# A change to a kernel

A Trainium2 kernel in raw Bass. Each change is traced through the code before it is run; then its result is given, and at the end why.

## The inputs

From the reference program:

~~~python
kernel_name = 'mk_xattn_seq_d2_seqx_r8_a01c1d'
~~~

The reference program's inputs, by name, type and shape:

~~~text
x: float32 [2, 512, 128]
ctx_768: float32 [2, 154, 96]
L0_xattn_Wq: float32 [128, 128]
L0_xattn_bq: float32 [128]
L0_xattn_Wk: float32 [96, 128]
L0_xattn_bk: float32 [128]
L0_xattn_Wv: float32 [96, 128]
L0_xattn_bv: float32 [128]
L0_xattn_Wo: float32 [128, 128]
L0_xattn_bo: float32 [128]
L0_xattn_ln_g: float32 [128]
L0_xattn_ln_b: float32 [128]
L0_xattn_W1: float32 [128, 512]
L0_xattn_b1: float32 [512]
L0_xattn_W2: float32 [512, 128]
L0_xattn_b2: float32 [128]
L1_xattn_Wq1: float32 [128, 1024]
L1_xattn_Wk1: float32 [128, 1024]
L1_xattn_Wv1: float32 [128, 1024]
L1_xattn_Wo1: float32 [1024, 128]
L1_xattn_bo1: float32 [128]
L1_xattn_Wq2: float32 [128, 1024]
L1_xattn_Wk2: float32 [96, 1024]
L1_xattn_Wv2: float32 [96, 1024]
L1_xattn_Wo2: float32 [1024, 128]
L1_xattn_bo2: float32 [128]
L1_xattn_Wp: float32 [128, 1024]
L1_xattn_bp: float32 [1024]
L1_xattn_Wf: float32 [512, 128]
L1_xattn_bf: float32 [128]
L1_xattn_g1: float32 [128]
L1_xattn_b1: float32 [128]
L1_xattn_g2: float32 [128]
L1_xattn_b2: float32 [128]
L1_xattn_g3: float32 [128]
L1_xattn_b3: float32 [128]
~~~

## The kernel

This version passes the check below. Parts that the changes do not touch are left out, as marked.

~~~python
from contextlib import ExitStack
import concourse.bass as bass
from concourse import mybir
P = 128
D = 128
B = 2
N = 512
NT = B * N // P
TB = N // P
C = 96
S = 154
SC = S // 2
H = 16
HD0 = D // H
HD = 64
# ... lines 16 to 18 left out
NPAIR = B * H // 2
PAIRS = H // 2
NQUAD = B * 4
# ... lines 22 to 25 left out
AX = mybir.AxisListType.X
COL = dict(bq0=0, bk0=4, nq0=8, nk0=9, ln_g=10, ln_b=11, b1=12, g1=16, c1=17, g2=18, c2=19, g3=20, c3=21, bp=22)
NCOL = 30
ROW = dict(bv0=0, bo0=1, b20=2, bo1=3, bo2=4, bf=5)
def build(nc, a, out):
    ctx = ExitStack()
    with ctx:
        def sb(name, shape, dt=F32):
            return ctx.enter_context(nc.sbuf_tensor(name, shape, dt))
        def sem(name):
            return ctx.enter_context(nc.semaphore(name))
        cols = sb("cols", [P, NCOL])
        rows = sb("rows", [P, len(ROW), D])
        ident = sb("ident", [P, P])
        ones = sb("ones", [P, HD])
        ctxT = sb("ctxT", [C, B * S])
        X = sb("X", [P, NT, D])
        O = sb("O", [P, NT, D])
        XC = sb("XC", [P, NT, D])
        xnT = sb("xnT", [P, B * N])
        Wq = sb("Wq", [D, INNER])
        Wk = sb("Wk", [D, INNER])
        Wv = sb("Wv", [D, INNER])
        Wo = sb("Wo", [P, PAIRS, D])
        w1 = sb("w1", [D, FF])
# ... lines 51 to 63 stand in the diff
        rstd = sb("rstd", [P, TB, 1])
        pvs = sb("pvs", [P, N])
        work = sb("work", [P, 2, N])
        lnv = sb("lnv", [P, TB, 1])
# ... lines 68 to 76 stand in the diff
        wk0 = Vflat[0:C, 2560:3072].rearrange("p (t n) -> p t n", t=4)
# ... lines 78 to 89 stand in the diff
        half_done = sem("half_done")
        split_done = sem("split_done")
        v0_done = sem("v0_done")
# ... lines 93 to 101 stand in the diff
        pv0_done = sem("pv0_done")
        rinv0_done = sem("rinv0_done")
        norm0_done = sem("norm0_done")
        class Phase:
            def __init__(self, name, rows_of_chunk, chunks):
                self.KC, self.NC = rows_of_chunk, chunks
                self.NK = rows_of_chunk * chunks
                self.units = chunks
                self.name = name
# ... lines 111 to 126 stand in the diff
        xc_done = [sem(f"xc_done{i}") for i in range(4)]
        t_done = [sem(f"t_done{i}") for i in range(4)]
        xn_done = [sem(f"xn_done{i}") for i in range(4)]
        o_read = [sem(f"o_read{i}") for i in range(3)]
# ... lines 131 to 148 left out
        units, freed = [], {}
        def unit(key, semaphore, count):
            freed[key] = (semaphore, count)
            units.append(key)
        for n in range(6):
            unit(("q0", n), full_done, n + 1)
        unit(("v0",), v0_ready, 1)
        for i in range(NQUAD):
            for j in range(4):
                unit(("s0", i, j), exp0_done, 4 * i + j + 1)
# ... lines 159 to 170 stand in the diff
        unit(("t", 0), xn_done[0], B)
        for n in range(B * 2):
            unit(("w1", n), gelu_done, 2 * (n + 1))
        unit(("w2",), w2_read, B)
        unit(("t", 1), xn_done[1], B)
        for t in range(NT):
            unit(("v", 0, t), (va_done if t % 2 == 0 else vd_done)[0], t // 2 + 1)
        pair_units(self_att)
        for t in range(4):
            unit(("v", 1, t), (va_done if t % 2 == 0 else vd_done)[1], t // 2 + 1)
        unit(("o", 1), o_read[1], B)
        unit(("t", 2), xn_done[2], B)
        pair_units(cross_att)
        unit(("o", 2), o_read[2], B)
        unit(("t", 3), xn_done[3], B)
        for n in range(B * 4):
            unit(("wp", n), glu_done, n + 1)
# ... lines 188 to 203 stand in the diff
            def load(key, dst, src):
                sp.dma_start(dst, src).then_inc(ld[key], 16)
            load("xT", xnT[:, :], a["xT"])
            load("wq0", wq0, a["wq0"])
            load("cols", cols[:, :], a["cols"])
            load("ctxT", ctxT[:, :], a["ctxT"])
            load("wk0", wk0, a["wk0"])
            load("wv0", wv0, a["wv0"])
# ... lines 212 to 217 stand in the diff
            load("wv1", Wv[:, :], a["wv1"])
            load("wq1", Wq[:, :], a["wq1"])
            load("wk1", Wk[:, :], a["wk1"])
            load("wo1", Wo[:, :, :], a["wo1"].rearrange("(j p) d -> p j d", p=P))
# ... lines 222 to 249 stand in the diff
                sp.dma_start(y[:, b], O[:, TB * b:TB * (b + 1), :]).then_inc(stored, 16)
            sp.wait_ge(stored, 16 * B)
        @block.gpsimd
        def _(pool):
            steps = [0]
            def link(ins):
                steps[0] += 1
                ins.then_inc(pool_step, 1)
# ... lines 258 to 280 stand in the diff
        @block.scalar
        def _(act):
            steps = [0]
            def link(ins):
                steps[0] += 1
                ins.then_inc(act_step, 1)
                act.wait_ge(act_step, steps[0])
            exp_ln = "natural_log_exp_and_others"
            act.preload_act_table_set(exp_ln)
            for n in range(6):
                act.wait_ge(full_done, n + 1)
# ... lines 292 to 298 stand in the diff
                    act.wait_ge(norm, k)
                return act.activation(pvs[:, :], PV[:, :], ACT.Copy, scale=-1.0)
            def invert(done):
                link(act.activation(work[:, 0, :], DEN[:, :], ACT.Ln))
                act.activation(work[:, 1, :], work[:, 0, :], ACT.Exp, scale=-1.0).then_inc(done, 1)
            for i in range(NQUAD + 1):
                for j in range(4 if i < NQUAD else 0):
                    act.wait_ge(st0_done, 4 * i + j + 1)
                    if i >= 2:
                        act.wait_ge(pv0_done, i - 1)
                    act.activation(PT0[0:SC, i % 2, j], bank(("s0", i, j))[0:SC, :, :], ACT.Exp).then_inc(exp0_done, 1)
# ... lines 310 to 312 left out
            def gain_bias(n, g, c):
                for b in range(B):
                    act.wait_ge(var_done[n], b + 1)
                    link(act.activation(lnv[:, :, :], mv[:, :, 1:2], ACT.Ln))
                    act.activation(rstd[:, :, :], lnv[:, :, :], ACT.Exp, scale=-0.5).then_inc(rs_done[n], 1)
                    scale_features(n, g, c, b)
            def scale_features(n, g, c, b):
                act.wait_ge(t_done[n], b + 1)
                act.activation(xnT[:, b * N:(b + 1) * N], bank(("t", n))[:, b, :], ACT.Identity,
                               scale=cols[:, g:g + 1], bias=cols[:, c:c + 1]).then_inc(xn_done[n], 1)
            def values(n, tiles, r):
                for t in range(0, tiles, 2):
# ... lines 325 to 364 stand in the diff
                b = n // 2
                for mm in range(2):
                    m = 2 * (n % 2) + mm
                    act.activation(AT[:, m, b * N:(b + 1) * N], bank(("w1", n))[:, mm, :], ACT.Gelu,
                                   bias=cols[:, COL["b1"] + m:COL["b1"] + m + 1]).then_inc(gelu_done, 1)
# ... lines 370 to 376 stand in the diff
            attention(cross_att)
            gain_bias(3, COL["g3"], COL["c3"])
            for n in range(B * 4):
                act.wait_ge(wp_done, n + 1)
# ... lines 381 to 383 left out
                act.activation(work[:, n % 2, :], bank(("wp", n))[:, 0, :], ACT.Gelu,
                               bias=cols[:, COL["bp"] + 4 + m:COL["bp"] + 5 + m]).then_inc(gate_done, 1)
        @block.vector
        def _(dve):
            steps, ring = [0], [0]
            def link(ins):
                steps[0] += 1
                ins.then_inc(dve_step, 1)
                dve.wait_ge(dve_step, steps[0])
            def row(name):
                return rows[:, ROW[name], :]
            dve.wait_ge(ld["cols"], 16)
            def full(n):
                dve.wait_ge(q0_done, n + 1)
                if n >= 2:
                    dve.wait_ge(half_done, n - 1)
                    dve.wait_ge(split_done, n - 1)
                if n < 4:
                    dve.tensor_scalar(full0[:, n % 2, :], bank(("q0", n))[:, :, :].rearrange("p b n -> p (b n)"),
                                      cols[:, COL["bq0"] + n:COL["bq0"] + n + 1], HD0 ** -0.5,
                                      ALU.add, ALU.mult).then_inc(full_done, 1)
                else:
                    for u in range(2):
                        t = 2 * (n - 4) + u
                        ins = dve.tensor_scalar(full0[:, n % 2, u * B * S:(u + 1) * B * S], bank(("q0", n))[:, u, 0:B * S],
                                                cols[:, COL["bk0"] + t:COL["bk0"] + t + 1], None, ALU.add)
                    ins.then_inc(full_done, 1)
            def split(n):
                dve.wait_ge(half_done, n + 1)
                if n < 4:
# ... lines 414 to 420 stand in the diff
                if n + 1 < 6:
                    full(n + 1)
                split(n)
            dve.wait_ge(v0_done, 1)
            dve.wait_ge(v0_zero, 1)
            dve.wait_ge(ld["rows"], 16)
            for c in range(4):
                ins = dve.tensor_tensor(V0[:, c, :, 0:HD0],
                                        bank(("v0",))[0:SC, 0, c * D:(c + 1) * D].rearrange("p (h e) -> p h e", h=H),
                                        row("bv0")[0:SC].rearrange("p (h e) -> p h e", h=H), ALU.add)
            ins.then_inc(v0_ready, 1)
            dve.wait_ge(ld["x"], 16)
            for t in range(NT):
                ins = dve.tensor_tensor(X[:, t, :], X[:, t, :], row("b20"), ALU.add)
            link(ins)
            def take():
# ... lines 437 to 443 stand in the diff
                                      take()[:, 0:2 * S].rearrange("p (h k) -> p h k", h=2), AX,
                                      ALU.max).then_inc(m_free, 1)
            for qt in range(TB):
                maxima0(0, qt)
            def negated(n):
                m = take()
                link(dve.tensor_scalar(mneg[0:n, 0, :], m[0:n, :], -1.0, None, ALU.mult))
                dve.scalar_tensor_tensor(mneg[0:n, 1, :], m[0:n, :], -1.0, mneg[0:n, 0, :].bitcast(F32),
                                         ALU.mult, ALU.subtract).then_inc(m_free, 1)
            def divide(dst, done):
                dve.tensor_tensor(pvs[:, :], pvs[:, :], work[:, 1, :], ALU.mult)
                link(dve.tensor_tensor(work[:, 0, :], DEN[:, :], work[:, 1, :], ALU.mult))
                dve.scalar_tensor_tensor(dst, work[:, 0, :], -2.0, pvs[:, :], ALU.add, ALU.mult).then_inc(done, 1)
# ... lines 457 to 467 left out
            def layernorm(n, src, b):
# ... lines 469 to 475 left out
                dve.tensor_scalar(v, v, EPS, None, ALU.add).then_inc(var_done[n], 1)
# ... lines 477 to 493 left out
            for b in range(B):
                dve.wait_ge(o_done[0], b + 1)
# ... lines 496 to 499 left out
            for b in range(B):
                dve.wait_ge(w2_done, b + 1)
                ins = dve.tensor_tensor(O[:, half(b), :], tiles(("w2",), b), O[:, half(b), :], ALU.add)
                ins.then_inc(w2_read, 1)
                dve.wait_ge(w2_read, b + 1)
                link(dve.tensor_tensor(X[:, half(b), :], O[:, half(b), :], X[:, half(b), :], ALU.add))
                layernorm(1, X, b)
            def values(n, tiles_, r):
                for t in range(1, tiles_, 2):
                    dve.wait_ge(v_done[n], t + 1)
                    dve.tensor_copy(V[0:r, t, :].rearrange("p (u n) -> p u n", u=2),
                                    bank(("v", n, t))[0:r]).then_inc(vd_done[n], 1)
# ... lines 512 to 550 stand in the diff
                ins.then_inc(o_read[n], 1)
                dve.wait_ge(o_read[n], b + 1)
                link(dve.tensor_tensor(X[:, half(b), :], O[:, half(b), :], X[:, half(b), :], ALU.add))
# ... lines 554 to 559 left out
            attention(cross_att)
            for b in range(B):
                residual(2, "bo2", b)
            for n in range(B * 4):
                b, m = n // 4, n % 4
                dve.wait_ge(gate_done, n + 1)
                dve.scalar_tensor_tensor(AT[:, m, b * N:(b + 1) * N], bank(("wp", n))[:, 1, :],
                                         cols[:, COL["bp"] + m:COL["bp"] + m + 1], work[:, n % 2, :],
                                         ALU.add, ALU.mult).then_inc(glu_done, 1)
            for b in range(B):
                dve.wait_ge(wf_done, b + 1)
                link(add_row(O, tiles(("wf",), b), "bf", b))
# ... lines 572 to 589 stand in the diff
                    if key not in seen:
                        seen.add(key)
                        pe.wait_ge(ld[key], 16)
            loaded("xT", "wq0")
            for n in range(4):
                u = claim(("q0", n))
                for b in range(B):
                    ins = pe.matmul(u[:, b, :], wq0[:, n, :], xnT[:, b * N:(b + 1) * N], start=True, stop=True)
                ins.then_inc(q0_done, 1)
            loaded("ctxT", "wk0", "wv0")
# ... lines 600 to 608 left out
            def scores_max0(b, qt):
                for hp in range(H // 2):
                    m = claim_m()
                    for v in range(2):
                        h = 2 * hp + v
                        g, t = h // 4, h % 4
                        q = slice(b * N + qt * P, b * N + (qt + 1) * P)
                        ins = pe.matmul(m[:, v * S:(v + 1) * S], Q0[32 * g:32 * g + 24, t, q],
                                        K0[32 * g:32 * g + 24, t, b * S:(b + 1) * S], start=True, stop=True)
# ... lines 618 to 626 stand in the diff
            pe.wait_ge(split_done, 6)
            for qt in range(TB):
                scores_max0(0, qt)
            turn_maxima(lambda qt: mx0[:, 0, qt, :], H)
            for i in range(NQUAD + 1):
                if i < NQUAD:
                    b, g = i // 4, i % 4
                    pe.wait_ge(mrow0, 16 * 8 * (b + 1))
                    for j in range(4):
                        u = claim(("s0", i, j))
# ... lines 637 to 644 left out
                if i >= 1:
# ... lines 646 to 658 left out
                    ins.then_inc(pv0_done, 1)
            def project_out(key, done, act_tiles, w, n, ready):
                u = claim(key)
                for b in range(B):
                    pe.wait_ge(*ready(b))
                    for t in range(TB):
                        for m in range(n):
                            ins = pe.matmul(u[:, b, t * P:(t + 1) * P], act_tiles[:, m, (TB * b + t) * P:(TB * b + t + 1) * P],
                                            w[:, m, :], start=(m == 0), stop=(m == n - 1))
                    ins.then_inc(done, 1)
            def turn(n):
# ... lines 670 to 689 left out
            def values(n, tiles, r, src, w, ready):
                for t in range(tiles):
                    ready(t)
                    u = claim(("v", n, t))
                    for v in range(2):
                        ins = pe.matmul(u[0:r, v, :], src[:, t * r:(t + 1) * r], w[:, v * N:(v + 1) * N], start=True, stop=True)
                    ins.then_inc(v_done[n], 1)
            def project(ph, i, wk, src):
                u = claim((ph.name, "proj", i))
                b, j = i // PAIRS, i % PAIRS
# ... lines 700 to 774 stand in the diff
            pe.wait_ge(va_done[1], 2)
# ... lines 776 to 782 stand in the diff
                pe.wait_ge(xn_done[3], b + 1)
                u = claim(("wp", n))
                pe.matmul(u[:, 0, :], wp[:, FF + m * P:FF + (m + 1) * P], xnT[:, b * N:(b + 1) * N], start=True, stop=True)
                pe.matmul(u[:, 1, :], wp[:, m * P:(m + 1) * P], xnT[:, b * N:(b + 1) * N],
                          start=True, stop=True).then_inc(wp_done, 1)
            project_out(("wf",), wf_done, AT, wf, 4, lambda b: (glu_done, 4 * (b + 1)))
def kernel(**inputs):
    import numpy as np
# ... lines 791 to 794 left out
    def bands(w):
        k = w.shape[0]
        heads = w.reshape(k, 4, 4, HD0)
# ... lines 798 to 802 left out
    cols = np.zeros((P, NCOL), x.dtype)
# ... lines 804 to 809 left out
    for key, name in (("ln_g", "L0_xattn_ln_g"), ("ln_b", "L0_xattn_ln_b"), ("g1", "L1_xattn_g1"), ("c1", "L1_xattn_b1"),
                      ("g2", "L1_xattn_g2"), ("c2", "L1_xattn_b2"), ("g3", "L1_xattn_g3"), ("c3", "L1_xattn_b3")):
# ... lines 812 to 814 left out
    rows = np.stack([get(n) for n in ("L0_xattn_bv", "L0_xattn_bo", "L0_xattn_b2", "L1_xattn_bo1", "L1_xattn_bo2", "L1_xattn_bf")])
    wo0 = np.zeros((4, 32, 4, D), x.dtype)
    wo0[:, 0:HD0] = get("L0_xattn_Wo").reshape(4, 4, HD0, D).transpose(1, 2, 0, 3)
    arrays = {
        "x": x, "xT": x.reshape(B * N, D).T, "ctxT": ctx.reshape(B * S, C).T,
        "wq0": bands(get("L0_xattn_Wq")), "wk0": bands(get("L0_xattn_Wk")), "wv0": get("L0_xattn_Wv"),
        "wo0": wo0.reshape(P, 4, D), "w1": get("L0_xattn_W1"), "w2": get("L0_xattn_W2"),
        "wq1": get("L1_xattn_Wq1"), "wk1": get("L1_xattn_Wk1"), "wv1": get("L1_xattn_Wv1"), "wo1": get("L1_xattn_Wo1"),
        "wq2": get("L1_xattn_Wq2"), "wk2": get("L1_xattn_Wk2"), "wv2": get("L1_xattn_Wv2"), "wo2": get("L1_xattn_Wo2"),
# ... lines 824 to 829 stand in the diff
        array = np.ascontiguousarray(array)
        feed[f"in_{name}"] = array
        args[name] = nc.dram_tensor(f"in_{name}", array.shape, mybir.dt.from_np(array.dtype), kind="ExternalInput").ap()
    out = nc.dram_tensor("out_y", (B, N, D), F32, kind="ExternalOutput").ap()
# ... lines 834 to 836 left out
~~~

## The check

Each version is built for the chip and then run in the instruction-level simulator with its race detector on. The run must end, and the outputs must be finite and agree with the reference within bounds. A version can fail by a data race, a semaphore race, a deadlock, NaN or inf, wrong values, a read of memory that it has not written, or a refusal by the build. The simulator fills memory that was never written with NaN and refuses most reads of bytes that still belong to an earlier tile.

## Change 1, to the kernel above

~~~diff
--- before.py
+++ after.py
@@ -51,13 +51,19 @@
         w2 = sb("w2", [P, 4, D])
         wp = sb("wp", [D, 2 * FF])
         wf = sb("wf", [P, 4, D])
-        R = sb("R", [P, 3, 4, 2, N], F32R)
+        R = sb("R", [P, 3, 2, 2, N], F32R)
         PT = sb("PT", [P, 2, 8, N])
         V = sb("V", [P, NT, INNER])
         AT = sb("AT", [P, 8, B * N])
-        psums = sb("psums", [P, 2, N])
+        psums = sb("psums", [P, 2, 2, N])
+        maxw = sb("maxw", [P, 2, TB, P])
+        mrows = sb("mrows", [P, 2, N], F32R)
+        onesr = sb("onesr", [P, P], F32R)
+        denw = sb("denw", [P, PAIRS, 32])
+        sel = sb("sel", [P, PAIRS, P], F32R)
+        recs = sb("recs", [HD, N])
+        recw = sb("recw", [P, N], F32R)
         mx0 = sb("mx0", [P, B, TB, H])
-        mx = sb("mx", [P, 2, TB, 2])
         mneg = sb("mneg", [H, 2, N], F32R)
         st6 = sb("st6", [P, TB, 6])
         mv = sb("mv", [P, TB, 2])
@@ -68,9 +74,10 @@
         Rflat = R[:, :, :, :, :].rearrange("p a b c n -> p (a b c n)")
         Q0 = Rflat[:, 0:4 * B * N].rearrange("p (t n) -> p t n", t=4)
         K0 = Rflat[:, 4096:4096 + 4 * B * S].rearrange("p (t n) -> p t n", t=4)
-        half0 = Rflat[:, 6144:8192].rearrange("p (u n) -> p u n", u=2)
         PTflat = PT[:, :, :, :].rearrange("p a b n -> p (a b n)")
         full0 = PTflat[:, 0:2048].rearrange("p (u n) -> p u n", u=2)
+        half0 = PTflat[:, 2048:4096].rearrange("p (u n) -> p u n", u=2)
+        selflat = psums[:, 0, :, :].rearrange("p h n -> p (h n)")
         Vflat = V[:, :, :].rearrange("p t n -> p (t n)")
         V0 = Vflat[0:SC, 0:2048].rearrange("p (c h e) -> p c h e", c=4, h=H)
         wq0 = Vflat[:, 2048:2560].rearrange("p (t n) -> p t n", t=4)
@@ -78,12 +85,12 @@
         wo0 = Vflat[:, 3072:3584].rearrange("p (t n) -> p t n", t=4)
         wv0 = Vflat[0:C, 3584:3712]
         PT0 = PT[:, :, :, :].rearrange("p a (j c) n -> p a j c n", c=2)
-        PT1 = PT[:, :, :, :].rearrange("p a (h c) n -> p a h c n", c=4)
+        PT1 = PT[:, :, :, :].rearrange("p a (c h) n -> p a c h n", h=2)
         ST = [ctx.enter_context(nc.psum_tensor(f"ST{i}", [P, 2, N], F32)) for i in range(2)]
         PV = ctx.enter_context(nc.psum_tensor("PV", [P, N], F32))
         DEN = ctx.enter_context(nc.psum_tensor("DEN", [P, N], F32))
         M = [ctx.enter_context(nc.psum_tensor(f"M{i}", [P, N], F32)) for i in range(2)]
-        ld = {k: sem(f"ld_{k}") for k in ("xT", "wq0", "wk0", "ctxT", "wv0", "cols", "rows", "x", "ident", "wo0",
+        ld = {k: sem(f"ld_{k}") for k in ("xT", "wq0", "wk0", "ctxT", "wv0", "cols", "rows", "x", "ident", "wo0", "sel",
                                           "w1", "w2", "wq1", "wk1", "wv1", "wo1", "wq2", "wk2", "wv2", "wo2", "wp", "wf")}
         q0_done = sem("q0_done")
         full_done = sem("full_done")
@@ -93,9 +100,11 @@
         v0_ready = sem("v0_ready")
         v0_zero = sem("v0_zero")
         ones_set = sem("ones_set")
-        kones_set = sem("kones_set")
+        consts_set = sem("consts_set")
         m_full = sem("m_full")
         m_free = sem("m_free")
+        t_full = sem("t_full")
+        mrow_set = sem("mrow_set")
         mrow0 = sem("mrow0")
         st0_done = sem("st0_done")
         exp0_done = sem("exp0_done")
@@ -111,16 +120,19 @@
                 self.proj = sem(f"{name}_proj")
                 self.hi = sem(f"{name}_hi")
                 self.lo = sem(f"{name}_lo")
-                self.mrow = sem(f"{name}_mrow")
                 self.st = sem(f"{name}_st")
                 self.exp = sem(f"{name}_exp")
                 self.sum = sem(f"{name}_sum")
                 self.pv = sem(f"{name}_pv")
                 self.pvs = sem(f"{name}_pvs")
-                self.rinv = sem(f"{name}_rinv")
                 self.den = sem(f"{name}_den")
+                self.rec = sem(f"{name}_rec")
+                self.rhi = sem(f"{name}_rhi")
+                self.rlo = sem(f"{name}_rlo")
+                self.bc = sem(f"{name}_bc")
                 self.norm = sem(f"{name}_norm")
-                self.smax = 2 * TB if chunks == 4 else TB
+            def spread(self, c):
+                return range(4 * c // self.units, 4 * (c + 1) // self.units)
         self_att = Phase("self", P, 4)
         cross_att = Phase("cross", SC, 2)
         o_done = [sem(f"o_done{i}") for i in range(3)]
@@ -159,12 +171,18 @@
         def pair_units(ph):
             order = [("proj", 0), ("proj", 1)]
             for i in range(NPAIR):
-                if i + 2 < NPAIR:
-                    order.append(("proj", i + 2))
-                order += [("st", i, n) for n in range(ph.units)]
+                for c in range(ph.units):
+                    order.append(("st", i, c))
+                    if i == 11:
+                        order += [("bc", 0, m) for m in ph.spread(c)]
+                    if c == 1 and i + 2 < NPAIR:
+                        order.append(("proj", i + 2))
+            order += [("bc", 1, m) for m in range(4)]
             for key in order:
                 if key[0] == "proj":
                     unit((ph.name,) + key, ph.lo, key[1] + 1)
+                elif key[0] == "bc":
+                    unit((ph.name,) + key, ph.norm, 4 * key[1] + key[2] + 1)
                 else:
                     unit((ph.name,) + key, ph.exp, key[1] * ph.units + key[2] + 1)
         unit(("o", 0), o_read[0], B)
@@ -188,16 +206,20 @@
         unit(("wf",), y_done, B)
         place = {key: n for n, key in enumerate(units)}
         per_b = TB * H // 2
-        turned = {("layer0", 0): per_b + 1, ("layer0", 1): 2 * per_b + 2}
+        turned0 = (per_b + 1, 2 * per_b + 2)
         uses = 2 * per_b + 2
+        max_bank, turn_bank = [n % 2 for n in range(uses)], []
         for ph in (self_att, cross_att):
+            ph.first_turn = len(turn_bank)
             for i in range(NPAIR):
-                uses += ph.smax + 1
-                turned[ph.name, i] = uses
+                max_bank += [(uses + n) % 2 for n in range(2 * ph.units)]
+                uses += 2 * ph.units
+                turn_bank.append(uses % 2)
+                uses += 1
         def bank(key):
             return ST[place[key] % 2]
-        def reg(i, kind):
-            return R[:, i % 3, ("AQ", "BQ", "AK", "BK").index(kind)]
+        def head(h):
+            return slice(HD * h, HD * (h + 1))
         block = ctx.enter_context(nc.Block())
         @block.sync
         def _(sp):
@@ -212,6 +234,7 @@
             load("rows", rows[:, :, :], a["rows"])
             load("ident", ident[:, :], a["ident"])
             load("wo0", wo0, a["wo0"])
+            load("sel", selflat, a["sel"])
             load("x", X[:, :, :], a["x"].rearrange("b (t p) d -> p (b t) d", p=P))
             load("w1", w1[:, :], a["w1"])
             load("w2", w2[:, :, :], a["w2"].rearrange("(m p) d -> p m d", p=P))
@@ -222,28 +245,17 @@
             load("wp", wp[:, :], a["wp"])
             load("wf", wf[:, :, :], a["wf"].rearrange("(m p) d -> p m d", p=P))
             for b in range(B):
-                sp.wait_ge(m_free, turned["layer0", b])
+                sp.wait_ge(m_free, turned0[b])
                 for part in range(2):
                     for g in range(4):
                         sp.dma_start(Q0[32 * g + 24 + part:32 * g + 25 + part, :, b * N:(b + 1) * N].bitcast(F32),
                                      mneg[4 * g:4 * g + 4, part, :].bitcast(F32)).then_inc(mrow0, 16)
-            def maxima_rows(ph):
-                for i in range(NPAIR):
-                    sp.wait_ge(m_free, turned[ph.name, i])
-                    if i >= 3:
-                        sp.wait_ge(ph.st, ph.units * (i - 2))
-                    for part in range(2):
-                        sp.dma_start(reg(i, "BQ")[HD + part:HD + part + 1, :, :].bitcast(F32),
-                                     mneg[0:2, part, :].bitcast(F32)).then_inc(ph.mrow, 16)
-            sp.wait_ge(kones_set, 1)
-            maxima_rows(self_att)
             sp.wait_ge(self_att.proj, NPAIR)
             load("wv2", Wv[0:C, :], a["wv2"])
             load("wq2", Wq[:, :], a["wq2"])
             load("wk2", Wk[0:C, :], a["wk2"])
             sp.wait_ge(o_done[1], B)
             load("wo2", Wo[:, :, :], a["wo2"].rearrange("(j p) d -> p j d", p=P))
-            maxima_rows(cross_att)
             y = out.rearrange("b (t p) d -> p b t d", p=P)
             for b in range(B):
                 sp.wait_ge(y_done, b + 1)
@@ -258,23 +270,27 @@
                 pool.wait_ge(pool_step, steps[0])
             pool.memset(ones[:, :], 1.0).then_inc(ones_set, 1)
             pool.memset(V0, 0.0).then_inc(v0_zero, 1)
-            pool.wait_ge(pv0_done, NQUAD)
-            for i in range(3):
-                pool.memset(reg(i, "BQ")[HD:P, :, :].bitcast(F32), 0.0)
-                link(pool.memset(reg(i, "BK")[HD:P, :, :].bitcast(F32), 0.0))
-                ins = pool.memset(reg(i, "BK")[HD:HD + 2, :, :].bitcast(F32), 1.0)
-            ins.then_inc(kones_set, 1)
+            pool.memset(onesr[:, :].bitcast(F32), 1.0)
+            pool.memset(maxw[:, :, :, :], 0.0)
+            link(pool.memset(denw[:, :, :], 0.0))
+            pool.memset(denw[:, 0, PAIRS:32], 1.0)
+            for j in range(PAIRS):
+                pool.memset(denw[:, j, j:j + 1], 1.0)
+            pool.wait_ge(ld["sel"], 16)
+            pool.tensor_copy(sel[:, :, :].rearrange("p j m -> p (j m)"), selflat).then_inc(consts_set, 1)
+            pool.wait_ge(consts_set, 1)
             def sums(ph):
                 for i in range(NPAIR):
-                    pool.wait_ge(ph.exp, ph.units * (i + 1))
-                    if i >= 1:
-                        pool.wait_ge(ph.den, i)
                     p = PT1[0:ph.KC, i % 2]
-                    s = psums[0:ph.KC, :, :]
-                    ins = pool.tensor_tensor(s, p[:, :, 0, :], p[:, :, 1, :], ALU.add)
+                    s = psums[0:ph.KC, i % 2]
+                    pool.wait_ge(ph.exp, ph.units * i + 2)
+                    if i >= 2:
+                        pool.wait_ge(ph.den, i - 1)
+                    ins = pool.tensor_tensor(s, p[:, 0], p[:, 1], ALU.add)
                     for c in range(2, ph.NC):
                         link(ins)
-                        ins = pool.tensor_tensor(s, s, p[:, :, c, :], ALU.add)
+                        pool.wait_ge(ph.exp, ph.units * i + c + 1)
+                        ins = pool.tensor_tensor(s, s, p[:, c], ALU.add)
                     ins.then_inc(ph.sum, 1)
             sums(self_att)
             sums(cross_att)
@@ -292,7 +308,7 @@
                 if n >= 2:
                     act.wait_ge(split_done, n - 1)
                 w = B * N if n < 4 else 2 * B * S
-                act.activation(half0[:, n % 2, 0:w], full0[:, n % 2, 0:w], ACT.Copy).then_inc(half_done, 1)
+                act.activation(half0[:, n % 2, 0:w].bitcast(F32R), full0[:, n % 2, 0:w], ACT.Copy).then_inc(half_done, 1)
             def copy_pv(pv, norm, k):
                 act.wait_ge(pv, k + 1)
                 if k >= 1:
@@ -325,40 +341,53 @@
                     act.wait_ge(v_done[n], t + 1)
                     act.activation(V[0:r, t, :].rearrange("p (u n) -> p u n", u=2), bank(("v", n, t))[0:r],
                                    ACT.Copy).then_inc(va_done[n], 1)
-            def halves(ph, i):
+            def leading(ph, i):
                 act.wait_ge(ph.proj, i + 1)
-                if i >= 3:
-                    act.wait_ge(ph.st, ph.units * (i - 2))
                 u = bank((ph.name, "proj", i))
-                for kind, r0, src, w, scale in (("AQ", 0, 0, N, HD ** -0.5), ("AK", 0, 1, ph.NK, 1.0),
-                                                ("BQ", 0, 0, N, HD ** -0.5), ("AK", HD, 1, ph.NK, 1.0)):
-                    for h in range(2):
-                        ins = act.activation(reg(i, kind)[r0:r0 + HD, h, 0:w], u[HD * h:HD * h + HD, src, 0:w],
-                                             ACT.Copy, scale=scale)
+                if ph.NK == N:
+                    ins = act.activation(R[:, i % 3, 0], u[:, :, :], ACT.Copy)
+                else:
+                    act.activation(R[:, i % 3, 0, 0], u[:, 0, :], ACT.Copy)
+                    ins = act.activation(R[:, i % 3, 0, 1, 0:ph.NK], u[:, 1, 0:ph.NK], ACT.Copy)
                 ins.then_inc(ph.hi, 1)
-            def exponentials(ph, i):
-                per = ph.units // 2
-                for n in range(ph.units):
-                    act.wait_ge(ph.st, ph.units * i + n + 1)
-                    if i >= 2:
-                        act.wait_ge(ph.pv, i - 1)
-                        act.wait_ge(ph.sum, i - 1)
-                    h, c = n // per, 2 * (n % per)
-                    act.activation(PT1[0:ph.KC, i % 2, h, c:c + 2, :], bank((ph.name, "st", i, n))[0:ph.KC, :, :],
-                                   ACT.Exp).then_inc(ph.exp, 1)
+            turns = [0]
+            def maxima_rows(i):
+                k = turns[0]
+                turns[0] += 1
+                act.wait_ge(t_full, k + 1)
+                act.activation(mrows[:, i % 2, :], M[turn_bank[k]][:, :], ACT.Copy).then_inc(mrow_set, 1)
+            def exponentials(ph, i, c):
+                act.wait_ge(ph.st, ph.units * i + c + 1)
+                if i >= 2 and c == 0:
+                    act.wait_ge(ph.pv, i - 1)
+                    act.wait_ge(ph.sum, i - 1)
+                act.activation(PT1[0:ph.KC, i % 2, c], bank((ph.name, "st", i, c))[0:ph.KC, :, :],
+                               ACT.Exp, scale=HD ** -0.5).then_inc(ph.exp, 1)
+            def weighted(ph, i):
+                act.wait_ge(ph.pv, i + 1)
+                b, j = i // PAIRS, i % PAIRS
+                act.activation(AT[:, j, b * N:(b + 1) * N], PV[:, :], ACT.Copy).then_inc(ph.pvs, 1)
+            def inverse_leading(ph, b):
+                act.wait_ge(ph.rec, ph.units * (b + 1))
+                act.activation(recw[0:HD, :], recs[:, :], ACT.Copy).then_inc(ph.rhi, 1)
             def attention(ph):
-                halves(ph, 0)
-                halves(ph, 1)
+                leading(ph, 0)
+                leading(ph, 1)
+                maxima_rows(0)
                 for i in range(NPAIR + 1):
-                    if i + 2 < NPAIR:
-                        halves(ph, i + 2)
-                    if i >= 1:
-                        copy_pv(ph.pv, ph.norm, i - 1).then_inc(ph.pvs, 1)
-                    if i >= 1:
-                        act.wait_ge(ph.den, i)
-                        invert(ph.rinv)
-                    if i < NPAIR:
-                        exponentials(ph, i)
+                    for c in range(ph.units):
+                        if i < NPAIR:
+                            exponentials(ph, i, c)
+                        if i == 10 and c == 0:
+                            inverse_leading(ph, 0)
+                        if c == 1:
+                            if i >= 1:
+                                weighted(ph, i - 1)
+                            if i + 2 < NPAIR:
+                                leading(ph, i + 2)
+                    if i + 1 < NPAIR:
+                        maxima_rows(i + 1)
+                inverse_leading(ph, 1)
             gain_bias(0, COL["ln_g"], COL["ln_b"])
             for n in range(B * 2):
                 act.wait_ge(w1_done, n + 1)
@@ -370,7 +399,6 @@
             act.preload_act_table_set(exp_ln)
             gain_bias(1, COL["g1"], COL["c1"])
             values(0, NT, P)
-            act.wait_ge(kones_set, 1)
             attention(self_att)
             values(1, 4, SC)
             gain_bias(2, COL["g2"], COL["c2"])
@@ -414,7 +442,7 @@
                     w, dst, mask = B * N, Q0[:, n, :], COL["nq0"]
                 else:
                     w, dst, mask = 2 * B * S, K0[:, 2 * (n - 4):2 * (n - 4) + 2, :].rearrange("p t n -> p (t n)"), COL["nk0"]
-                dve.scalar_tensor_tensor(dst, half0[:, n % 2, 0:w].bitcast(F32), cols[:, mask:mask + 1],
+                dve.scalar_tensor_tensor(dst, half0[:, n % 2, 0:w], cols[:, mask:mask + 1],
                                          full0[:, n % 2, 0:w], ALU.mult, ALU.add).then_inc(split_done, 1)
             full(0)
             for n in range(6):
@@ -437,7 +465,7 @@
                 k = ring[0]
                 ring[0] += 1
                 dve.wait_ge(m_full, k + 1)
-                return M[k % 2]
+                return M[max_bank[k]]
             def maxima0(b, qt):
                 for hp in range(H // 2):
                     dve.tensor_reduce(mx0[:, b, qt, 2 * hp:2 * hp + 2],
@@ -512,39 +540,58 @@
             def trailing(ph, i):
                 dve.wait_ge(ph.hi, i + 1)
                 u = bank((ph.name, "proj", i))
+                r = R[:, i % 3]
+                if ph.NK == N:
+                    ins = dve.tensor_tensor(r[:, 1], u[:, :, :], r[:, 0].bitcast(F32), ALU.subtract)
+                else:
+                    dve.tensor_tensor(r[:, 1, 0], u[:, 0, :], r[:, 0, 0].bitcast(F32), ALU.subtract)
+                    ins = dve.tensor_tensor(r[:, 1, 1, 0:ph.NK], u[:, 1, 0:ph.NK], r[:, 0, 1, 0:ph.NK].bitcast(F32),
+                                            ALU.subtract)
+                ins.then_inc(ph.lo, 1)
+            def maxima(ph, i, c):
                 for h in range(2):
-                    dve.scalar_tensor_tensor(reg(i, "AQ")[HD:2 * HD, h, :], u[HD * h:HD * h + HD, 0, :], HD ** -0.5,
-                                             reg(i, "AQ")[0:HD, h, :].bitcast(F32), ALU.mult, ALU.subtract)
-                    ins = dve.tensor_tensor(reg(i, "BK")[0:HD, h, 0:ph.NK], u[HD * h:HD * h + HD, 1, 0:ph.NK],
-                                            reg(i, "AK")[0:HD, h, 0:ph.NK].bitcast(F32), ALU.subtract)
-                ins.then_inc(ph.lo, 1)
-            def maxima(ph, i):
-                for n in range(ph.smax):
                     m = take()
                     if ph.NC == 4:
-                        h, qt = n // TB, n % TB
-                        ins = dve.tensor_reduce(mx[:, i % 2, qt, h:h + 1], m[:, :], AX, ALU.max)
+                        ins = dve.tensor_reduce(maxw[:, i % 2, c, HD * h:HD * h + 1], m[:, :], AX, ALU.max, negate=True)
                     else:
-                        ins = dve.tensor_reduce(mx[:, i % 2, n, :], m[:, 0:2 * S].rearrange("p (h k) -> p h k", h=2),
-                                                AX, ALU.max)
+                        ins = dve.tensor_reduce(maxw[:, i % 2, 2 * c:2 * c + 2, HD * h],
+                                                m[:, 0:2 * S].rearrange("p (t k) -> p t k", t=2), AX, ALU.max, negate=True)
                     ins.then_inc(m_free, 1)
+            def inverse(ph, b, c):
+                w = N // ph.units
+                dve.wait_ge(ph.den, PAIRS * (b + 1))
+                dve.reciprocal(recs[:, c * w:(c + 1) * w], DEN[0:HD, c * w:(c + 1) * w]).then_inc(ph.rec, 1)
+            def inverse_trailing(ph, b):
+                dve.wait_ge(ph.rhi, b + 1)
+                dve.tensor_tensor(recw[HD:P, :], recs[:, :], recw[0:HD, :].bitcast(F32), ALU.subtract).then_inc(ph.rlo, 1)
+            def normalise(ph, b, m):
+                dve.wait_ge(ph.bc, 4 * b + m + 1)
+                dve.wait_ge(ph.pvs, PAIRS * b + 2 * m + 2)
+                t = AT[:, 2 * m:2 * m + 2, b * N:(b + 1) * N]
+                dve.tensor_tensor(t, bank((ph.name, "bc", b, m))[:, :, :], t, ALU.mult).then_inc(ph.norm, 1)
             def attention(ph):
                 trailing(ph, 0)
                 trailing(ph, 1)
-                maxima(ph, 0)
-                negated(2)
-                for i in range(NPAIR + 1):
-                    if i + 1 < NPAIR:
-                        maxima(ph, i + 1)
-                    if i + 2 < NPAIR:
-                        trailing(ph, i + 2)
-                    if i + 1 < NPAIR:
-                        dve.wait_ge(ph.mrow, 32 * (i + 1))
-                        negated(2)
-                    if i >= 1:
-                        dve.wait_ge(ph.rinv, i)
-                        b, j = (i - 1) // PAIRS, (i - 1) % PAIRS
-                        divide(AT[:, j, b * N:(b + 1) * N], ph.norm)
+                for c in range(ph.units):
+                    maxima(ph, 0, c)
+                for i in range(NPAIR):
+                    for c in range(ph.units):
+                        if i + 1 < NPAIR:
+                            maxima(ph, i + 1, c)
+                        if i == 11:
+                            for m in ph.spread(c):
+                                normalise(ph, 0, m)
+                        if c == 1 and i + 2 < NPAIR:
+                            trailing(ph, i + 2)
+                        if i == 9:
+                            inverse(ph, 0, c)
+                        if i == 10 and c == 0:
+                            inverse_trailing(ph, 0)
+                for c in range(ph.units):
+                    inverse(ph, 1, c)
+                inverse_trailing(ph, 1)
+                for m in range(4):
+                    normalise(ph, 1, m)
             def residual(n, name, b):
                 dve.wait_ge(o_done[n], b + 1)
                 ins = add_row(O, tiles(("o", n), b), name, b)
@@ -572,18 +619,19 @@
                 dve.tensor_tensor(O[:, half(b), :], O[:, half(b), :], X[:, half(b), :], ALU.add).then_inc(y_done, 1)
         @block.tensor
         def _(pe):
-            ring = [0]
+            m_uses, m_count = [], [0, 0]
             seen = set()
             def claim(key):
                 k = place[key]
                 if k >= 2:
                     pe.wait_ge(*freed[units[k - 2]])
                 return ST[k % 2]
-            def claim_m():
-                k = ring[0]
-                ring[0] += 1
+            def claim_m(turn=False):
+                k = len(m_uses)
                 if k >= 2:
-                    pe.wait_ge(m_free, k - 1)
+                    pe.wait_ge(*m_uses[k - 2])
+                m_count[turn] += 1
+                m_uses.append((mrow_set if turn else m_free, m_count[turn]))
                 return M[k % 2]
             def loaded(*keys):
                 for key in keys:
@@ -618,9 +666,8 @@
                     ins.then_inc(m_full, 1)
             def turn_maxima(get, n):
                 loaded("ident")
-                waited = ring[0]
+                pe.wait_ge(m_free, m_count[0])
                 m = claim_m()
-                pe.wait_ge(m_free, waited)
                 for qt in range(TB):
                     ins = pe.transpose(m[0:n, qt * P:(qt + 1) * P], get(qt), ident[:, :])
                 ins.then_inc(m_full, 1)
@@ -700,75 +747,103 @@
                 pe.matmul(u[:, 0, :], Wq[:, j * P:(j + 1) * P], xnT[:, b * N:(b + 1) * N], start=True, stop=True)
                 pe.matmul(u[:, 1, 0:ph.NK], wk[:, j * P:(j + 1) * P], src[:, b * ph.NK:(b + 1) * ph.NK],
                           start=True, stop=True).then_inc(ph.proj, 1)
-            def scores_max(ph, i, n):
-                m = claim_m()
-                if n == 0:
+            def scores_max(ph, i, c):
+                if c == 0:
+                    pe.wait_ge(ph.hi, i + 1)
+                r = R[:, i % 3, 0]
+                for h in range(2):
+                    m = claim_m()
+                    for qt, at in ((c, 0),) if ph.NC == 4 else ((2 * c, 0), (2 * c + 1, S)):
+                        ins = pe.matmul(m[:, at:at + ph.NK], r[head(h), 0, qt * P:(qt + 1) * P], r[head(h), 1, 0:ph.NK],
+                                        start=True, stop=True)
+                    ins.then_inc(m_full, 1)
+            def turn_pair(i):
+                pe.wait_ge(m_free, m_count[0])
+                m = claim_m(turn=True)
+                for qt in range(TB):
+                    ins = pe.transpose(m[:, qt * P:(qt + 1) * P], maxw[:, i % 2, qt, :], ident[:, :])
+                ins.then_inc(t_full, 1)
+            def scores(ph, i, c):
+                if c == 0:
                     pe.wait_ge(ph.lo, i + 1)
-                heads = [(n // TB, 0)] if ph.NC == 4 else [(0, 0), (1, S)]
-                for h, at in heads:
-                    ins = pe.matmul(m[:, at:at + ph.NK], reg(i, "AQ")[:, h, (n % TB) * P:(n % TB + 1) * P],
-                                    reg(i, "AK")[:, h, 0:ph.NK], start=True, stop=True)
-                ins.then_inc(m_full, 1)
-            def scores(ph, i):
-                pe.wait_ge(ph.mrow, 32 * (i + 1))
-                per = ph.units // 2
-                for n in range(ph.units):
-                    u = claim((ph.name, "st", i, n))
-                    h = n // per
-                    for v in range(2):
-                        c = 2 * (n % per) + v
-                        k = slice(c * ph.KC, (c + 1) * ph.KC)
-                        pe.matmul(u[0:ph.KC, v, :], reg(i, "AK")[:, h, k], reg(i, "AQ")[:, h, :], start=True, stop=False)
-                        ins = pe.matmul(u[0:ph.KC, v, :], reg(i, "BK")[:, h, k], reg(i, "BQ")[:, h, :],
-                                        start=False, stop=True)
-                    ins.then_inc(ph.st, 1)
+                u = claim((ph.name, "st", i, c))
+                k = slice(c * ph.KC, (c + 1) * ph.KC)
+                for part_k, part_q in ((0, 0), (0, 1), (1, 0)):
+                    for h in range(2):
+                        pe.matmul(u[0:ph.KC, h, :], R[head(h), i % 3, part_k, 1, k], R[head(h), i % 3, part_q, 0, :],
+                                  start=(part_k + part_q == 0), stop=False)
+                return u
+            def less_maxima(ph, i, c, u):
+                if c == 0:
+                    pe.wait_ge(mrow_set, ph.first_turn + i + 1)
+                for h in range(2):
+                    ins = pe.matmul(u[0:ph.KC, h, :], onesr[head(h), 0:ph.KC], mrows[head(h), i % 2, :], start=False, stop=True)
+                ins.then_inc(ph.st, 1)
+            def weigh(ph, n):
+                i, c = n // ph.units, n % ph.units
+                b, j = i // PAIRS, i % PAIRS
+                pe.wait_ge(ph.exp, n + 1)
+                if c == 0 and i >= 1:
+                    pe.wait_ge(ph.pvs, i)
+                for h in range(2):
+                    ins = pe.matmul(PV[head(h), :], V[0:ph.KC, b * ph.NC + c, (2 * j + h) * HD:(2 * j + h + 1) * HD],
+                                    PT1[0:ph.KC, i % 2, c, h, :], start=(c == 0), stop=(c == ph.NC - 1))
+                if c == ph.NC - 1:
+                    ins.then_inc(ph.pv, 1)
+            def denominators(ph, i):
+                b, j = i // PAIRS, i % PAIRS
+                pe.wait_ge(ph.sum, i + 1)
+                if j == 0 and b >= 1:
+                    pe.wait_ge(ph.rec, ph.units * b)
+                for h in range(2):
+                    ins = pe.matmul(DEN[32 * h:32 * h + 32, :], denw[0:ph.KC, j, :], psums[0:ph.KC, i % 2, h, :],
+                                    start=(j == 0), stop=(j == PAIRS - 1))
+                ins.then_inc(ph.den, 1)
+            def spread_inverse(ph, b, m):
+                pe.wait_ge(ph.rlo, b + 1)
+                u = claim((ph.name, "bc", b, m))
+                for v in range(2):
+                    ins = pe.matmul(u[:, v, :], sel[:, 2 * m + v, :], recw[:, :], start=True, stop=True)
+                ins.then_inc(ph.bc, 1)
             def attention(ph, wk, src):
                 project(ph, 0, wk, src)
                 project(ph, 1, wk, src)
-                for n in range(ph.smax):
-                    scores_max(ph, 0, n)
-                turn_maxima(lambda qt: mx[:, 0, qt, :], 2)
+                for c in range(ph.units):
+                    scores_max(ph, 0, c)
+                turn_pair(0)
                 for i in range(NPAIR + 1):
-                    if i + 2 < NPAIR:
-                        project(ph, i + 2, wk, src)
+                    for c in range(ph.units):
+                        n = i * ph.units + c
+                        if i < NPAIR:
+                            u = scores(ph, i, c)
+                            if c > 0:
+                                less_maxima(ph, i, c, u)
+                        if i + 1 < NPAIR:
+                            scores_max(ph, i + 1, c)
+                        if 0 <= n - 2 < NPAIR * ph.units:
+                            weigh(ph, n - 2)
+                        if i < NPAIR and c == 0:
+                            less_maxima(ph, i, c, u)
+                        if i == 11:
+                            for m in ph.spread(c):
+                                spread_inverse(ph, 0, m)
+                        if c == 1 and i + 2 < NPAIR:
+                            project(ph, i + 2, wk, src)
                     if i >= 1:
-                        k = i - 1
-                        pe.wait_ge(ph.exp, ph.units * i)
-                        if k >= 1:
-                            pe.wait_ge(ph.pvs, k)
-                    for c in range(ph.NC):
-                        if i >= 1:
-                            b, j = k // PAIRS, k % PAIRS
-                            for h in range(2):
-                                ins = pe.matmul(PV[HD * h:HD * (h + 1), :],
-                                                V[0:ph.KC, b * ph.NC + c, (2 * j + h) * HD:(2 * j + h + 1) * HD],
-                                                PT1[0:ph.KC, k % 2, h, c, :], start=(c == 0), stop=(c == ph.NC - 1))
-                            if c == ph.NC - 1:
-                                ins.then_inc(ph.pv, 1)
-                        if i + 1 < NPAIR:
-                            for n in range(2):
-                                scores_max(ph, i + 1, 2 * c + n)
-                    if i >= 1:
-                        pe.wait_ge(ph.sum, i)
-                        if i >= 2:
-                            pe.wait_ge(ph.norm, i - 1)
-                        for h in range(2):
-                            ins = pe.matmul(DEN[HD * h:HD * (h + 1), :], ones[0:ph.KC, :], psums[0:ph.KC, h, :],
-                                            start=True, stop=True)
-                        ins.then_inc(ph.den, 1)
-                    if i < NPAIR:
-                        scores(ph, i)
+                        denominators(ph, i - 1)
                     if i + 1 < NPAIR:
-                        turn_maxima(lambda qt: mx[:, (i + 1) % 2, qt, :], 2)
+                        turn_pair(i + 1)
+                for m in range(4):
+                    spread_inverse(ph, 1, m)
             loaded("wv1", "wq1", "wk1", "wo1")
             values(0, NT, P, xnT, Wv, lambda t: pe.wait_ge(xn_done[1], t // TB + 1))
-            pe.wait_ge(kones_set, 1)
+            pe.wait_ge(consts_set, 1)
             pe.wait_ge(va_done[0], NT // 2)
             pe.wait_ge(vd_done[0], NT // 2)
             attention(self_att, Wk, xnT)
             loaded("wv2")
             values(1, 4, SC, ctxT, Wv[0:C, :], lambda t: None)
-            project_out(("o", 1), o_done[1], AT, Wo, PAIRS, lambda b: (self_att.norm, PAIRS * (b + 1)))
+            project_out(("o", 1), o_done[1], AT, Wo, PAIRS, lambda b: (self_att.norm, 4 * (b + 1)))
             loaded("wq2", "wk2")
             turn(2)
             pe.wait_ge(xn_done[2], B)
@@ -776,7 +851,7 @@
             pe.wait_ge(vd_done[1], 2)
             attention(cross_att, Wk[0:C, :], ctxT)
             loaded("wo2", "wp", "wf")
-            project_out(("o", 2), o_done[2], AT, Wo, PAIRS, lambda b: (cross_att.norm, PAIRS * (b + 1)))
+            project_out(("o", 2), o_done[2], AT, Wo, PAIRS, lambda b: (cross_att.norm, 4 * (b + 1)))
             turn(3)
             for n in range(B * 4):
                 b, m = n // 4, n % 4
@@ -824,6 +899,12 @@
         "wp": get("L1_xattn_Wp"), "wf": get("L1_xattn_Wf"), "cols": cols,
         "rows": np.broadcast_to(rows, (P,) + rows.shape), "ident": np.eye(P, dtype=x.dtype),
     }
+    sel = np.zeros((P, PAIRS, P), x.dtype)
+    for j in range(PAIRS):
+        for h in range(2):
+            sel[32 * h + j, j, HD * h:HD * (h + 1)] = 1
+            sel[HD + 32 * h + j, j, HD * h:HD * (h + 1)] = 1
+    arrays["sel"] = sel.reshape(P, PAIRS * P)
     nc = bacc.Bacc("TRN2", target_bir_lowering=False, num_devices=1)
     feed, args = {}, {}
     for name, array in arrays.items():
~~~

### Trace

1. Diff in order.
- Buffers: `R` halves, `psums` doubles; new `maxw`, `mrows`, `onesr`, `denw`, `sel`, `recs`, `recw`; `mx` goes.
- Views: `half0` moves to `PTflat[2048:4096]`, `selflat` lies on `psums[:, 0]`, `PT1` becomes (c h).
- Semaphores: `consts_set`, `t_full`, `mrow_set`; per phase `rec`, `rhi`, `rlo`, `bc` in, `mrow`, `rinv` out.
- Units: `bc` keys; `max_bank`/`turn_bank`.
- SP: `sel` load in, `maxima_rows` DMAs out.
- Pool: constants, per-chunk sums.
- ACT: `leading`, `maxima_rows`, `exponentials` with scale, `weighted`, `inverse_leading`.
- DVE: `trailing`, negated maxima, `inverse`, `normalise`.
- PE: `claim_m(turn)`, `scores`/`less_maxima`/`weigh`/`denominators`/`spread_inverse`. Host: `sel`.

2. Space per partition. `R` goes from 49152 to 24576 bytes. Added: `psums` 4096, `maxw` 4096, `mrows` 4096, `onesr` 512, `denw` 1024, `sel` 4096, `recs` 2048, `recw` 2048, in all 22016. The total shrinks. PSUM stays at 2*2+1+1+2 = 8 banks.

3. Aliases. `Rflat` has 3*2*2*512 = 6144 elements; K0 ends at 4096+4*308 = 5328, which fits. Does `half0` in PT collide with PT0? PT0 is written after `st0_done`, and PE issues those scores after `pe.wait_ge(split_done, 6)`, by when all half0 reads are over. Does R get layer-1 data while Q0/K0 are still read? `leading` waits `ph.proj`, whose matmuls follow layer 0 on PE, and the Trainium skill's TensorE page says that MATMULs start and complete in program order. Closed.

4. Constants. `selflat` holds 1024 floats and is loaded under `ld["sel"]`. Pool copies it out and waits `consts_set` before `sums` overwrites `psums[0]`. `denw` is zeroed, linked, then given disjoint ones: columns 8..31 at j=0 and column j for each j. The `maxw` memset precedes `consts_set`: each core works in order, and an instruction completes once all eight have. PE waits `consts_set`, then `m_full` orders DVE's first `maxw` write. Closed.

5. M ring. Layer 0 uses 2*32+2 = 66 claims, all non-turn, with banks k%2; `turned0` = (33, 66). Self adds 8 max claims and one turn per pair; pair 0 uses claims 66..73 and its turn is 74, bank 0. Pair 1 starts at 75, bank 1. PE's `len(m_uses)` gives the same numbers. Cross adds 4+1 per pair, matching c in {0,1} times two heads. `take()` counts only `m_full` increments and turns go to `t_full`, so DVE's index skips turns as `max_bank` does. `m_uses[k-2]` names the right semaphore and count.

6. maxw/mrows reuse. DVE writes `maxw[(i+1)%2]` after `m_full` of scores_max(i+1), behind turn_pair(i-1) on PE. `turn_pair` waits `m_free` for every maximum. ACT writes `mrows[(i+1)%2]` after turn_pair(i+1), behind less_maxima(i-1). The transpose has -max at rows 0 and 64 and zeros elsewhere, so 64 ones times `mrows[head(h)]` gives -max of head h. `scale=HD ** -0.5` then multiplies the whole difference; a rounded maximum cancels in the division.

7. R reuse. leading(i+2) writes slot (i-1)%3 after `proj` i+3, issued at c=1 of trip i, past scores(i-1). The three products hi·hi, hi·lo, lo·hi are those of the old stacks. In cross only 0:154 of the K part is written, and only that is read.

8. Row tiles. Heads at rows 0 and 64 could collide in one bank. In `scores` head h writes `u[:, h]`, a bank of its own. In `scores_max` each head claims another M bank, and reusing one waits for its reader. PV and DEN use different columns with the full row tile, in different quadrants. DEN's start at j=0 clears only its own quadrant, so sums over j=0..7 survive.

9. ST claims, self trip i. Order is st0, st1, proj(i+2), st2, st3. st2 waits exp(i,1); st3 waits lo(i+3 as count), from DVE after maxima(i+1,1), already fed. proj waits exp(i,0), which needs less_maxima(i,0), issued at c=0. weigh(i,0) at c=2 waits `pvs` i, given by weighted(i-1) at ACT's c=1 after `pv` i from weigh(i-1,3) at PE's c=1. No cycle. At i=16, n-2 = 62, 63 finish pair 15.

10. Trip 11, self: st0, bc0, st1, bc1, proj13, st2, bc2, st3, bc3. bc1 waits norm 1; DVE gives that after maxima(12,0), issued earlier. st2 waits norm 2, and bc2 waits lo 14 from trailing(13), which follows leading(13). Cross: st0, bc0, bc1, st1, bc2, bc3, proj13. bc1 waits exp(11,0), bc3 exp(11,1), proj13 norm 3; all producers run before needing later PE work. Trip 12 is ordinary.

11. Denominators. denominators(7) ends trip 8, giving den 8; DVE's trip-9 `inverse` slices (4x128, or 2x256) follow fed maxima. denominators(8), ending trip 9, waits `rec` = units. ACT's inverse_leading at trip 10 then gives `rhi`, DVE gives `rlo`, and spread_inverse(0,0) waits it. For b=1, `recw` is rewritten after `rec` 2*units, behind normalise(0,3), which waited `bc` 4. Is `recs` overwritten too early? inverse_trailing(0) waited `rhi` 1, which ends ACT's read; its own read ends with `rlo` 1, which PE waited for before the `bc` that normalise(0,m) waited for, ahead of inverse(1). Closed. Rows 8..31 of DEN hold pair 0's sums, so the reciprocals are finite.

12. Sums. Pool waits exp units*i+2, then c+1 per chunk, with `link` between in-place adds; `psums[i%2]` waits den i-1, when pair i-2 has been read. PT1 reuse waits `pv` and `sum` i-1, which is pair i-2. exp(11,0) needs pair 9's sum, which needs den 8. No cycle.

13. AT. `normalise(b,m)` waits pvs 8b+2m+2, covering both pairs; project_out waits norm 4(b+1). `sel` rows 32h+j and 64+32h+j pick leading and trailing reciprocals of pair j. SP loads wq2/wk2/wv2 after proj 16, past the last reads. Self to cross, PV and DEN are free since project_out waited norm 8, implying pvs 16 and rec.

14. Operands. F32R matmuls pair F32R with F32R; `denw`/`psums` and `maxw`/`ident` are F32. DVE takes one PSUM input at most; `inverse_trailing` has both SBUF inputs at partition 0. Pool touches only SBUF. The Trainium skill does not say how `negate=True` is applied; read as negating the result, it fits. Left-out lines may hold other M users; none is visible.

15. Weighing: no fault was found. The riskiest access is the DEN accumulation across eight pairs with its restart, closed by `pe.wait_ge(ph.rec, ph.units * b)`; next is the bc placement at trip 11, closed by matching unit order. The forecast is a pass.

Verdict before the run: it passes the check (chance of passing: 85 in 100).

### Result

The version passed the check. It also gave the right result on a Trainium2 chip.

## Why change 1 passed

A near version deadlocked:

~~~text
DeadlockException: Deadlock detected!
simulate(): machine quiescent with 26 timeline(s) still parked — deadlock:
  Core 0: ACT waits for PE, PE waits for DVE, DVE waits for ACT.
  Core 0: ACT is stuck at I-935 (Activation, kernel.py:350): cross_proj (Sem156) is 13 and must be >= 14. PE I-4768 (Matmult, kernel.py:748) would add 1, but comes 1 instruction after I-4767, where PE is stuck; 2 more instructions would
~~~

From that version to this one:

~~~diff
--- before.py
+++ after.py
@@ -579,4 +579,7 @@
                         if i + 1 < NPAIR:
                             maxima(ph, i + 1, c)
+                        if i == 11:
+                            for m in ph.spread(c):
+                                normalise(ph, 0, m)
                         if c == 1 and i + 2 < NPAIR:
                             trailing(ph, i + 2)
@@ -585,7 +588,4 @@
                         if i == 10 and c == 0:
                             inverse_trailing(ph, 0)
-                        if i == 11:
-                            for m in ph.spread(c):
-                                normalise(ph, 0, m)
                 for c in range(ph.units):
                     inverse(ph, 1, c)
~~~

The place most easily broken is cross trip 11, where `ph.units` is 2. `pair_units` lays out st(11,0), bc0, bc1, st(11,1), bc2, bc3, proj 13. `claim` makes each unit wait on the one two places back, so proj 13 waits for bc2's release, `ph.norm` >= 3. DVE supplies that in `normalise(ph, 0, 2)`.

In this version, DVE's c=1 turn runs the `normalise` loop over `ph.spread(c)` (m = 2, 3) before `if c == 1 and i + 2 < NPAIR: trailing(ph, i + 2)`. Those calls need only bc 3 and 4 and `pvs` 6 and 8, and PE issues bc2 and bc3 before `project(ph, 13, ...)`. The claim is therefore met.

The near version put the loop after `trailing(ph, 13)`. That call waits `ph.hi` 14 from ACT's `leading(ph, 13)`, which waits `ph.proj` 14 from PE's projection 13. PE is held on norm 3, which DVE has not reached. The message shows this ring: ACT has `cross_proj` at 13 and needs 14, the increment is in I-4768, and PE is stuck one instruction earlier at I-4767, likely the first matmul of that projection. It says PE waits for DVE without naming the semaphore; norm 3 follows from the code.

The deciding rule comes from the code: `claim` with the order in `pair_units`.

The trace in hindsight. The forecast was right. Step 10 decided it: its "bc3 exp(11,1), proj13 norm 3" recounts correctly. It closes the ring in the general words "all producers run before needing later PE work", without quoting that `normalise` precedes `trailing`, the order on which cross depends.

One false step: 10 says "Trip 12 is ordinary". In cross, st(12,0) stands two places after bc3 and waits norm 4; in self, st(12,1) does.

The 22016-byte sum, `turned0` = (33, 66), the turn at use 74 and the den, rec and pvs counts all recount. Step 14 left the effect of `negate=True` as a reading and noted left-out lines; the correct result settles that the maxima are usable as written.

To carry over. When units are added to a shared two-bank ring, list the ring order for each number of units and find which release every claim waits on. Then check that the releasing engine reaches it before any wait that depends on the claimed unit.
